# A change to a kernel

A Trainium2 kernel in Tile for eight cores. Each change is traced through the code before it is run; then its result is given, and at the end why.

## The inputs

From the reference program:

~~~python
kernel_name = 'mk_xattn_seq_d1_seqx_r2_2a8985'
def setup_float32(seed: int=0):
    np.random.seed(seed)
    _w = jnp.asarray
    def _rec_inputs():
        import jax
        import jax.numpy as jnp
        _rk = jax.random.key(0)
        x = -0.000125 + 0.9999 * jax.random.normal(jax.random.fold_in(_rk, 1), (8, 1024, 1024), jnp.float32)
        _lenS = 1024 - jax.random.randint(jax.random.fold_in(_rk, 7), (8,), 0, max(1, 1024 // 4) + 1, jnp.int32)
        _lenS2 = 64 - jax.random.randint(jax.random.fold_in(_rk, 8), (8,), 0, max(1, 64 // 4) + 1, jnp.int32)
        _ctx_1024P = jax.random.normal(jax.random.fold_in(_rk, 11), (8, 16, 512), jnp.float32)
        _ctx_1024c = jax.random.dirichlet(jax.random.fold_in(_rk, 511), 0.3 * jnp.ones((16,), jnp.float32), (8, 64))
        _ctx_1024t = jnp.einsum('bsk,bkd->bsd', _ctx_1024c, _ctx_1024P)
        _ctx_1024t = _ctx_1024t * jax.lax.rsqrt(jnp.mean(jnp.square(_ctx_1024t)) + 1e-12) * 0.953939
        ctx_1024 = 4.13588e-05 + 0.999923 * (_ctx_1024t + 0.3 * jax.random.normal(jax.random.fold_in(_rk, 611), (8, 64, 512), jnp.float32))
        return (x, ctx_1024)
    x, ctx_1024 = _rec_inputs()
    def _L0_xattn_setup():
        import jax, jax.numpy as jnp
        import numpy as np
        EPS = 1e-06
        def _rmsnorm(x, w):
            var = jnp.mean(jnp.square(x), axis=-1, keepdims=True)
            return x * jax.lax.rsqrt(var + EPS) * w
        key = jax.random.key(0)
        ks = jax.random.split(key, 6)
        B, N, M = (4, 2048, 1024)
        d_model, memory_dim = (1024, 512)
        hidden_states = jax.random.normal(ks[0], (B, N, d_model), dtype=jnp.float32)
        memory = jax.random.normal(ks[1], (B, M, memory_dim), dtype=jnp.float32)
        W_mem = jax.random.normal(ks[2], (d_model, memory_dim), dtype=jnp.float32) / np.sqrt(memory_dim)
        W_gate = jax.random.normal(ks[3], (d_model, 2 * d_model), dtype=jnp.float32) / np.sqrt(2 * d_model)
        b_gate = jax.random.normal(ks[4], (d_model,), dtype=jnp.float32) * 0.01
        norm_w = jnp.ones((d_model,), dtype=jnp.float32)
        return {'hidden_states': hidden_states, 'memory': memory, 'W_mem': W_mem, 'W_gate': W_gate, 'b_gate': b_gate, 'norm_w': norm_w}
    _L0_xattn_all = _L0_xattn_setup()
    _L0_xattn_in = {k: v for k, v in _L0_xattn_all.items() if k in ('W_mem', 'W_gate', 'b_gate', 'norm_w')}
    del _L0_xattn_all
    return {'x': x, 'ctx_1024': ctx_1024, 'L0_xattn_W_mem': _L0_xattn_in['W_mem'], 'L0_xattn_W_gate': _L0_xattn_in['W_gate'], 'L0_xattn_b_gate': _L0_xattn_in['b_gate'], 'L0_xattn_norm_w': _L0_xattn_in['norm_w']}
def setup_inputs():
    return {k: jnp.asarray(v).astype(jnp.bfloat16) for k, v in setup_float32(0).items()}
~~~

## The kernel

This version passes the check below.

~~~python
import concourse.bass as bass
from concourse import masks, mybir
from concourse.libnrt import get_dma_mask_from_physical, logical_to_physical_core_id
ALL = ("core_a", "core_b", "hbm")
BF = mybir.dt.bfloat16
F32 = mybir.dt.float32
I32 = mybir.dt.int32
ET = mybir.EngineType
AF = mybir.ActivationFunctionType
ALU = mybir.AluOpType
AX = mybir.AxisListType
EPS = 1e-6
CUT = 512
ORDER = (1, 2, 4, 5, 6, 3, 7)
GROUPS = (((1,), (2,), (4,), (5,), (6,), (3,), (7,)), ((1,), (2, 4), (5, 6), (3,), (7,)))
MW_ROWS = (slice(0, 64), slice(64, 128))
MP_ROWS = (slice(64, 128), slice(0, 64))
def input_shard_spec():
    return {
        "x": (ALL, None, None),
        "ctx_1024": ("core_a", None, None),
        "L0_xattn_W_mem": (("core_b", "hbm"), None),
        "L0_xattn_W_gate": ("hbm", None),
        "L0_xattn_b_gate": ("hbm",),
    }
def _peers(arm):
    base = arm.logical - arm.logical % 8
    found = []
    for q in range(8):
        phys = logical_to_physical_core_id(base + q, arm.node_id_4)
        found.append((q, phys, get_dma_mask_from_physical(arm.pa.phys, phys)))
    return found
def _split_masks(peers, n):
    return {q: ((1 << n) - 1) << (n * i) for i, (q, _, _) in enumerate(peers)}
def _single_masks(peers):
    taken = 0
    masks_of = {}
    for q, _, mask in sorted(peers, key=lambda p: bin(p[2]).count("1")):
        free = mask & ~taken
        masks_of[q] = free & -free
        taken |= masks_of[q]
    return [masks_of[q] for q, _, _ in peers]
def _halve(mask):
    bits = [1 << b for b in range(16) if mask >> b & 1]
    return sum(bits[::2]), sum(bits[1::2])
def kernel(tc, ins, outs):
    nc = tc.nc
    x, ctx = ins["x"], ins["ctx_1024"]
    w_mem, w_gate = ins["L0_xattn_W_mem"], ins["L0_xattn_W_gate"]
    b_gate, norm_w = ins["L0_xattn_b_gate"], ins["L0_xattn_norm_w"]
    out = outs[0]
    with (
        tc.sbuf_pool(name="keep", bufs=1) as keep,
        tc.sbuf_pool(name="work", bufs=2) as work,
        tc.psum_pool(name="psum", bufs=1) as psum,
    ):
        def tile(shape, name, dt=BF):
            return keep.tile(shape, dt, name=name)
        lands = [[tile([128, 1024], f"land{t}_{r}") for r in range(1, 8)] for t in range(8)]
        w1t = [tile([128, 4, 8, 128], f"w1t{g}") for g in range(2)]
        mp_own = tile([128, 2, 256], "mp_own")
        mp_far = tile([128, 6, 256], "mp_far")
        mwmp = tile([128, 1024], "mwmp")
        ident = tile([128, 128], "ident")
        warm = tile([128, 128], "warm")
        wms = tile([128, 2, 512], "wms")
        cx = tile([128, 2, 512], "cx")
        w2 = tile([128, 2, 1024], "w2")
        xs = [tile([128, 1024], f"x{t}") for t in range(2)]
        w1 = [keep.tile([128, 1024], BF, tag="ld", bufs=8, name=f"w1_{k}") for k in range(4)]
        bb = tile([128, 256], "bb")
        wb = tile([128, 1024], "wb")
        w2t = tile([128, 8, 256], "w2t")
        wms_t = tile([128, 4, 256], "wms_t")
        cx_t = tile([128, 4, 256], "cx_t")
        power_of = tile([128, 1], "power_of", F32)
        mp_o = tile([128, 8, 64], "mp_o")
        word = tile([128, 1], "word")
        said = tile([128, 1], "said")
        heard = [tile([128, 1], f"heard{k}") for k in range(2)]
        mp_p = tile([128, 4, 2, 64], "mp_p")
        p_mw = tile([64, 4, 256], "p_mw")
        def bank(tag, shape, dt, name):
            return psum.tile(shape, dt, tag=tag, bufs={"g": 4, "mc": 2}.get(tag, 1), name=name)
        with tc.manual_schedule(), tc.collective(
            replica_groups=[list(range(8))],
            shared_outs=[mp_far[:], mwmp[:], w1t[1][:]] + [h[:] for h in heard] + [l[:] for ls in lands for l in ls],
            sems=6 + len(GROUPS[0]) + len(GROUPS[1]),
        ) as cc:
            def exchange(width, n, dst, src, sem, alone=False):
                for arm in tc.SwitchCoreId([ET.Pool], n=128):
                    me = arm.logical % 8
                    first = me // width * width
                    peers = _peers(arm)[first:first + width]
                    if alone:
                        peers = [p for p in peers if p[0] != me]
                    own = _split_masks(peers, n)
                    cc.remote_dma_fused([
                        bass.RemoteDMATransfer(
                            dma_engine_mask=own[q],
                            src=src(q, me),
                            dst=bass.Dst(dst(me, q), rid=arm.pa.rid, pnc=phys % 8, write_sem=sem.sem),
                        )
                        for q, phys, _ in peers
                    ])
                cc.wait_inc(sem, n * (width - alone), acquire=[dst(0, 0) if width == 2 else dst(None, 0)])
            def share_w1(c):
                cols = slice(2 * c, 2 * c + 2)
                exchange(2, 16, lambda me, q: w1t[1][:, cols], lambda q, me: w1t[0][:, cols], cc.sems[2 + c], alone=True)
            def transposes(pt, src, n, base=0):
                for f in range(n):
                    nc.tensor.transpose(pt[:, f, :], src[:, (base + f) * 128:(base + f + 1) * 128], ident[:])
            nc.vector.memset(warm[:], 0.0)
            masks.make_identity(nc, ident[:])
            nc.gpsimd.memset(power_of[:], -0.5)
            cxr = ctx[:, :, :].rearrange("b m e -> (b m) e").rearrange("(j p) e -> p j e", p=128)
            wmr = w_mem[:, :].rearrange("(c p) e -> p c e", p=128)
            nc.sync.dma_start(out=cx[:, 0, :], in_=cxr[:, 0, :])
            nc.scalar.dma_start(out=cx[:, 1, :], in_=cxr[:, 1, :])
            nc.sync.dma_start(out=wms[:, 0, :], in_=wmr[:, 0, :])
            nc.scalar.dma_start(out=wms[:, 1, :], in_=wmr[:, 1, :])
            nc.scalar.dma_start(out=xs[0][:], in_=x[0, 0:128, :])
            def load_w1(k):
                nc.sync.dma_start(out=w1[k][:], in_=w_gate[k * 128:(k + 1) * 128, 0:1024])
            load_w1(0)
            load_w1(1)
            pid = nc.sync.partition_id()
            slot = nc.sync.snap(((pid >> 1) & 1) * 256)
            hi, lo = (pid >> 1) & 1, pid & 1
            near = [nc.sync.snap(1024 + a * 512 + b * 256) for a in (hi, 1 - hi) for b in (lo, 1 - lo)]
            for d, cols in enumerate(near):
                nc.sync.dma_start(out=w2[:, :, 256 * d:256 * d + 256], in_=w_gate[bass.ds(slot, 256), bass.ds(cols, 256)].rearrange("(c p) d -> p c d", p=128))
            pid = nc.vector.partition_id()
            col0 = nc.vector.snap((pid & 3) * 64)
            half0 = nc.vector.snap((pid & 1) * 512)
            half1 = nc.vector.snap(512 - (pid & 1) * 512)
            hi, lo = (pid >> 1) & 1, pid & 1
            chunks = [nc.vector.snap(a * 4 + b * 2) for a in (hi, 1 - hi) for b in (lo, 1 - lo)]
            block0 = nc.vector.snap((pid & 1) * 4)
            block1 = nc.vector.snap(4 - (pid & 1) * 4)
            pid = nc.scalar.partition_id()
            mine = nc.scalar.snap((pid & 1) * 512)
            other = nc.scalar.snap(512 - (pid & 1) * 512)
            def spin(n):
                pw = bank("sc", [128, 128], F32, "pw")
                for _ in range(n):
                    nc.tensor.matmul(pw[:], warm[:], warm[:], start=True, stop=True)
            spin(19)
            for c in range(2):
                pt = bank("g", [128, 4, 128], BF, "pt")
                transposes(pt, cx[:, c, :], 4)
                nc.vector.tensor_copy(cx_t[:, :, c * 128:(c + 1) * 128], pt[:])
            for c in range(2):
                pt = bank("mc", [128, 4, 128], BF, "pt")
                transposes(pt, wms[:, c, :], 4)
                nc.vector.tensor_scalar(wms_t[:, :, c * 128:(c + 1) * 128], pt[:], 0.5, None, ALU.mult)
            for c in range(2):
                pm = bank("g", [128, 256], F32, "pm")
                for e in range(4):
                    nc.tensor.matmul(pm[:], wms_t[:, e, c * 128:(c + 1) * 128], cx_t[:, e, :], start=(e == 0), stop=(e == 3))
                (nc.vector.tensor_copy, nc.scalar.copy)[c](mp_own[:, c, :], pm[:])
            def place_of(me, q):
                if me is None:
                    return mp_far[:]
                d = (me ^ q) & 3
                return mp_far[:, 2 * d - 2:2 * d, :]
            exchange(4, 4, place_of, lambda q, me: mp_own[:], cc.sems[0], alone=True)
            def turn_w1(k):
                pt = bank("mc" if k == 1 else "g", [128, 8, 128], BF, "pt")
                transposes(pt, w1[k], 8)
                (nc.vector.tensor_copy if k % 2 else nc.scalar.copy)(w1t[0][:, k, :, :], pt[:])
            turn_w1(0)
            nc.gpsimd.memset(bb[:, 0:1], 0.0)
            nc.sync.dma_start(out=bb[:], in_=b_gate[bass.ds(slot, 256)].partition_broadcast(128))
            for k in range(2, 4):
                nc.gpsimd.memset(w1[k][:, 0:1], 0.0)
                load_w1(k)
            def transpose_x(t):
                pt = bank("tr", [128, 8, 128], BF, "pt")
                transposes(pt, xs[t], 8)
                xt = work.tile([128, 8, 128], BF, name="xt")
                (nc.scalar.copy if t else nc.vector.tensor_copy)(xt[:], pt[:])
                return xt
            xt = transpose_x(0)
            turn_w1(1)
            share_w1(0)
            nc.gpsimd.memset(xs[1][:, 0:1], 0.0)
            nc.sync.dma_start(out=xs[1][:], in_=x[0, 128:256, :])
            def scores(xt):
                ps = bank("sc", [128, 64], F32, "ps")
                for f in range(8):
                    nc.tensor.matmul(ps[:], xt[:, f, :], mp_o[:, f, :], start=(f == 0), stop=(f == 7))
                return ps
            def peak(ps):
                nm = work.tile([128, 1], F32, name="nm")
                nc.vector.tensor_reduce(nm[:], ps[:], AX.X, ALU.max, negate=True)
                return nm
            def power(ps, nm):
                pe = work.tile([128, 64], F32, name="pe")
                sm = work.tile([128, 1], F32, name="sm")
                nc.scalar.activation(pe[:], ps[:], AF.Exp, bias=nm[:], accum_out=sm[:])
                return pe, sm
            def invert(sm):
                rs = work.tile([128, 1], F32, name="rs")
                nc.vector.reciprocal(rs[:], sm[:])
                return rs
            def share(pe, rs, first=False):
                at = work.tile([128, 2, 64], BF, name="at")
                twice = pe[:].unsqueeze(1).to_broadcast([128, 2, 64])
                if first:
                    nc.vector.tensor_scalar(at[:], twice, rs[:], None, ALU.mult)
                else:
                    nc.scalar.mul(at[:], twice, rs[:])
                return at
            def turn(at):
                pa = bank("sc", [128, 128], BF, "pa")
                nc.tensor.transpose(pa[:], at[:].rearrange("p a b -> p (a b)"), ident[:])
                return pa
            def settle(pa):
                att = work.tile([128, 128], BF, name="att")
                nc.vector.tensor_copy(att[:], pa[:])
                return att
            def gate(pg, xt, h, fs):
                for f in fs:
                    nc.tensor.matmul(pg[:], xt[:, f, :], w1t[h][:, :, f, :], start=(f == 0), stop=False)
            def contexts(pgs, att):
                pcs = []
                for h in range(2):
                    s = slice(512 * h, 512 * h + 512)
                    rows = MW_ROWS[h]
                    nc.tensor.matmul(pgs[h][:].rearrange("p a b -> p (a b)"), att[rows, :], mwmp[rows, s], start=False, stop=True)
                    pc = bank("mc", [128, 512], F32, "pc")
                    rows = MP_ROWS[h]
                    nc.tensor.matmul(pc[:], att[rows, :], mwmp[rows, s], start=True, stop=True)
                    pcs.append(pc)
                return pcs
            def fuse(t, pgs, pcs, ps):
                fu = work.tile([128, 1024], BF, name="fu")
                u = work.tile([128, 1024], BF, name="u")
                sq = work.tile([128, 1024], BF, name="sq", bufs=1)
                ssq = work.tile([128, 2], F32, name="ssq")
                fw = work.tile([128, 1024], BF, name="fw")
                v = work.tile([128, 1], F32, name="v")
                rstd = work.tile([128, 1], F32, name="rstd")
                ths, at = [], None
                for h in range(2):
                    th = work.tile([128, 512], BF, name="th")
                    nc.scalar.activation(th[:], pgs[h][:].rearrange("p a b -> p (a b)"), AF.Tanh, scale=0.5)
                    ths.append(th)
                for h in range(2):
                    nc.vector.scalar_tensor_tensor(u[:, 512 * h:512 * h + 512], ths[h][:], 1.0, pcs[h][:], ALU.add, ALU.mult)
                lo, hi = slice(0, CUT), slice(CUT, 1024)
                nc.vector.tensor_tensor(fu[:, 0:512], u[:, 0:512], xs[t][:, bass.ds(half0, 512)], ALU.add)
                nc.gpsimd.tensor_tensor(fw[:, 0:512], fu[:, 0:512], wb[:, 0:512], ALU.mult)
                nc.vector.tensor_tensor(fu[:, 512:1024], u[:, 512:1024], xs[t][:, bass.ds(half1, 512)], ALU.add)
                nc.scalar.activation(sq[:, lo], fu[:, lo], AF.Square, scale=1.0 / 32.0, accum_out=ssq[:, 0:1])
                if ps is not None:
                    pe, sm = power(ps, peak(ps))
                nc.vector.scalar_tensor_tensor(sq[:, hi], fu[:, hi], 1.0 / 1024.0, fu[:, hi], ALU.mult, ALU.mult, accum_out=ssq[:, 1:2])
                if ps is not None:
                    at = share(pe, invert(sm))
                nc.vector.tensor_scalar(v[:], ssq[:, 0:1], ssq[:, 1:2], EPS, ALU.add, ALU.add)
                if t > 1:
                    nc.gpsimd.tensor_copy(said[:], heard[t % 2][:])
                nc.gpsimd.tensor_tensor(rstd[:], v[:], power_of[:], ALU.pow)
                nc.vector.tensor_tensor(fw[:, 512:1024], fu[:, 512:1024], wb[:, 512:1024], ALU.mult)
                return fw, rstd, at
            def group_of(t, q):
                return next(g for g in GROUPS[t > 0] if q in g)
            def sem_of(t, q):
                place = GROUPS[t > 0].index(group_of(t, q))
                t = t % 2
                return cc.sems[6 + sum(len(GROUPS[k > 0]) for k in range(t)) + place]
            def call(t):
                told = heard[t % 2]
                for arm in tc.SwitchCoreId([ET.Pool], n=128):
                    if arm.logical % 8 == 0:
                        peers = _peers(arm)
                        nc.gpsimd.memset(lands[t][6][:, 0:1], 0.0)
                        nc.gpsimd.tensor_copy(word[:], lands[t][6][:, 0:1])
                        cc.remote_dma_fused([
                            bass.RemoteDMATransfer(
                                dma_engine_mask=m, src=word[:],
                                dst=bass.Dst(told[:], rid=arm.pa.rid, pnc=phys % 8, write_sem=cc.sems[4 + t % 2].sem),
                            )
                            for (q, phys, _), m in zip(peers, _single_masks(peers))
                        ])
                cc.wait_inc(cc.sems[4 + t % 2], 1, acquire=[told[:]])
            def finish(t, fw, rstd):
                ot = work.tile([128, 1024], BF, name="ot", bufs=3)
                nc.vector.tensor_scalar(ot[:], fw[:], rstd[:], None, ALU.mult)
                rows = slice(t * 128, (t + 1) * 128)
                for arm in tc.SwitchCoreId([ET.Pool, ET.SP], n=128):
                    peers = _peers(arm)
                    me = arm.logical % 8
                    root = peers[0][1]
                    if me == 0:
                        nc.sync.dma_start(out=out[0, rows, :], in_=ot[:])
                        for q in ORDER:
                            group = group_of(t, q)
                            if q == group[0]:
                                n = sum(bin(get_dma_mask_from_physical(peers[p][1], root)).count("1") for p in group)
                                cc.wait_inc(sem_of(t, q), n, acquire=[lands[t][p - 1][:] for p in group])
                            nc.sync.dma_start(out=out[q, rows, :], in_=lands[t][q - 1][:])
                    else:
                        sem = sem_of(t, me)
                        if me % 2:
                            masks_of = _halve(peers[0][2])
                            cc.remote_dma_fused([
                                bass.RemoteDMATransfer(
                                    dma_engine_mask=masks_of[h],
                                    src=ot[:, 512 * h:512 * h + 512],
                                    dst=bass.Dst(lands[t][me - 1][:, 512 - 512 * h:1024 - 512 * h], rid=arm.pa.rid, pnc=root % 8, write_sem=sem.sem),
                                )
                                for h in range(2)
                            ])
                        else:
                            cc.remote_dma(
                                lands[t][me - 1][:], ot[:], remote_sem=sem,
                                pid=root % 8, routing_id=arm.pa.rid, dma_engine_mask=peers[0][2],
                            )
            def pair():
                return [bank("g", [128, 4, 128], F32, "pg") for _ in range(2)]
            def gate_part(pg, xt, h, i):
                for f in range(8):
                    nc.tensor.matmul(pg[:, 2 * i:2 * i + 2, :], xt[:, f, :], w1t[h][:, 2 * i:2 * i + 2, f, :], start=(f == 0 and i == 0), stop=False)
            def turn_w2(i):
                pt = bank("tr" if i else "g", [128, 4, 2, 128], BF, "pt")
                for f in range(4):
                    for c in range(2):
                        nc.tensor.transpose(pt[:, f, c, :], w2[:, c, (4 * i + f) * 128:(4 * i + f + 1) * 128], ident[:])
                (nc.scalar.copy, nc.vector.tensor_copy)[i](w2t[:, 4 * i:4 * i + 4, :], pt[:].rearrange("p f c n -> p f (c n)"))
            turn_w2(0)
            pgs = pair()
            for f in range(8):
                nc.tensor.matmul(pgs[0][:, 0, :], xt[:, f, :], w1t[0][:, 0, f, :], start=(f == 0), stop=False)
            turn_w2(1)
            for f in range(8):
                nc.tensor.matmul(pgs[0][:, 1, :], xt[:, f, :], w1t[0][:, 1, f, :], start=False, stop=False)
            for d, chunk in enumerate(chunks):
                src = mp_far[:, 2 * d - 2:2 * d, :] if d else mp_own[:]
                nc.vector.tensor_scalar(mp_o[:, bass.ds(chunk, 2), :], src[:, :, bass.ds(col0, 64)], 1.0 / 16.0, None, ALU.mult)
            for i, block in enumerate((block1, block0)):
                nc.vector.tensor_scalar(mp_p[:, :, i, :], mp_o[:, bass.ds(block, 4), :], 16.0, None, ALU.mult)
            def memory_part(pm, j, fs):
                for f in fs:
                    src = mp_far[:, f - 2, :] if f > 1 else mp_own[:, f, :]
                    nc.tensor.matmul(pm[:], src[:, j * 128:(j + 1) * 128], w2t[:, f, :], start=(f == 0), stop=(f == 7))
                if f == 7:
                    for i in range(2):
                        s = slice(64 * i, 64 * i + 64)
                        nc.vector.scalar_tensor_tensor(p_mw[:, 2 * j + i, :], pm[s, :], 2.0, bb[s, :], ALU.mult, ALU.add)
            def slot_of(me, q):
                if me is None:
                    return mwmp[:]
                h = (me ^ q) & 1
                o = 512 * h + (me >> 1 & 1) * 256
                return mwmp[MW_ROWS[h], o:o + 256]
            pms = [bank("mc", [128, 256], F32, "pm") for _ in range(2)]
            for j in range(2):
                memory_part(pms[j], j, range(2))
            memory_part(pms[0], 0, range(2, 8))
            turn_w1(2)
            turn_w1(3)
            share_w1(1)
            memory_part(pms[1], 1, range(2, 8))
            exchange(4, 4, slot_of, lambda q, me: p_mw[:, q % 4, :], cc.sems[1])
            nc.gpsimd.memset(wb[:, 0:1], 0.0)
            for t in range(2, 8):
                xs.append(keep.tile([128, 1024], BF, tag="ld", bufs=8, name=f"x{t}"))
                nc.gpsimd.memset(xs[t][:, 0:1], 0.0)
                nc.sync.dma_start(out=xs[t][:], in_=x[0, t * 128:(t + 1) * 128, :])
            gate_part(pgs[1], xt, 1, 0)
            ps = scores(xt)
            pe, sm = power(ps, peak(ps))
            nc.scalar.dma_start(out=wb[:, 0:512], in_=norm_w[bass.ds(mine, 512)].partition_broadcast(128))
            nc.scalar.dma_start(out=wb[:, 512:1024], in_=norm_w[bass.ds(other, 512)].partition_broadcast(128))
            at = share(pe, invert(sm), first=True)
            pt = bank("g", [128, 4, 128], BF, "pt")
            for f in range(4):
                nc.tensor.transpose(pt[:, f, :], mp_p[:, f, :, :].rearrange("p a b -> p (a b)"), ident[:])
            for h in range(2):
                rows, s = MP_ROWS[h], slice(512 * h, 512 * h + 512)
                nc.vector.tensor_copy(mwmp[rows, s], pt[rows].rearrange("p f c -> p (f c)"))
            gate_part(pgs[0], xt, 0, 1)
            att = settle(turn(at))
            nxt = transpose_x(1)
            gate_part(pgs[1], xt, 1, 1)
            pcs = contexts(pgs, att)
            for t in range(1, 8):
                xt = nxt
                ps = scores(xt)
                fw, rstd, at = fuse(t - 1, pgs, pcs, ps)
                pgs = pair()
                gate(pgs[0], xt, 0, range(8))
                if t < 7:
                    nxt = transpose_x(t + 1)
                n = 4 if t < 7 else 6
                gate(pgs[1], xt, 1, range(n))
                pa = turn(at)
                finish(t - 1, fw, rstd)
                if t > 1:
                    call(t - 2)
                att = settle(pa)
                gate(pgs[1], xt, 1, range(n, 8))
                pcs = contexts(pgs, att)
            fw, rstd, _ = fuse(7, pgs, pcs, None)
            finish(7, fw, rstd)
~~~

## The check

Each version is built for the chip and then run in the instruction-level simulator with its race detector on. The run must end, and the outputs must be finite and agree with the reference within bounds. A version can fail by a data race, a semaphore race, a deadlock, NaN or inf, wrong values, a read of memory that it has not written, or a refusal by the build. The simulator fills memory that was never written with NaN and refuses most reads of bytes that still belong to an earlier tile. Tile gives a tile its slot at its first write; tiles of one tag take their slots in the order in which the code first writes them, while other ready work may be reordered; a deadlock over slots is found when the kernel is built.

## Change 1, to the kernel above

~~~diff
--- before.py
+++ after.py
@@ -77,7 +77,7 @@
         mp_o = tile([128, 8, 64], "mp_o")
         word = tile([128, 1], "word")
         said = tile([128, 1], "said")
-        heard = [tile([128, 1], f"heard{k}") for k in range(2)]
+        heard = [tile([128, 1], f"heard{k}") for k in range(6)]
         mp_p = tile([128, 4, 2, 64], "mp_p")
         p_mw = tile([64, 4, 256], "p_mw")
         def bank(tag, shape, dt, name):
@@ -85,7 +85,7 @@
         with tc.manual_schedule(), tc.collective(
             replica_groups=[list(range(8))],
             shared_outs=[mp_far[:], mwmp[:], w1t[1][:]] + [h[:] for h in heard] + [l[:] for ls in lands for l in ls],
-            sems=6 + len(GROUPS[0]) + len(GROUPS[1]),
+            sems=7 + len(GROUPS[0]) - 1 + len(GROUPS[1]) - 1 + 3,
         ) as cc:
             def exchange(width, n, dst, src, sem, alone=False):
                 for arm in tc.SwitchCoreId([ET.Pool], n=128):
@@ -261,31 +261,33 @@
                     at = share(pe, invert(sm))
                 nc.vector.tensor_scalar(v[:], ssq[:, 0:1], ssq[:, 1:2], EPS, ALU.add, ALU.add)
                 if t > 1:
-                    nc.gpsimd.tensor_copy(said[:], heard[t % 2][:])
+                    nc.gpsimd.tensor_copy(said[:], heard[t - 2][:])
                 nc.gpsimd.tensor_tensor(rstd[:], v[:], power_of[:], ALU.pow)
                 nc.vector.tensor_tensor(fw[:, 512:1024], fu[:, 512:1024], wb[:, 512:1024], ALU.mult)
                 return fw, rstd, at
             def group_of(t, q):
                 return next(g for g in GROUPS[t > 0] if q in g)
             def sem_of(t, q):
-                place = GROUPS[t > 0].index(group_of(t, q))
-                t = t % 2
-                return cc.sems[6 + sum(len(GROUPS[k > 0]) for k in range(t)) + place]
+                groups = GROUPS[t > 0]
+                place = groups.index(group_of(t, q))
+                if place == len(groups) - 1:
+                    return cc.sems[7 + t % 3]
+                return cc.sems[10 + (len(GROUPS[0]) - 1 if t % 2 else 0) + place]
             def call(t):
-                told = heard[t % 2]
+                told = heard[t]
                 for arm in tc.SwitchCoreId([ET.Pool], n=128):
                     if arm.logical % 8 == 0:
                         peers = _peers(arm)
-                        nc.gpsimd.memset(lands[t][6][:, 0:1], 0.0)
-                        nc.gpsimd.tensor_copy(word[:], lands[t][6][:, 0:1])
+                        nc.gpsimd.memset(lands[t][2][:, 0:1], 0.0)
+                        nc.gpsimd.tensor_copy(word[:], lands[t][2][:, 0:1])
                         cc.remote_dma_fused([
                             bass.RemoteDMATransfer(
                                 dma_engine_mask=m, src=word[:],
-                                dst=bass.Dst(told[:], rid=arm.pa.rid, pnc=phys % 8, write_sem=cc.sems[4 + t % 2].sem),
+                                dst=bass.Dst(told[:], rid=arm.pa.rid, pnc=phys % 8, write_sem=cc.sems[4 + t % 3].sem),
                             )
                             for (q, phys, _), m in zip(peers, _single_masks(peers))
                         ])
-                cc.wait_inc(cc.sems[4 + t % 2], 1, acquire=[told[:]])
+                cc.wait_inc(cc.sems[4 + t % 3], 1, acquire=[told[:]])
             def finish(t, fw, rstd):
                 ot = work.tile([128, 1024], BF, name="ot", bufs=3)
                 nc.vector.tensor_scalar(ot[:], fw[:], rstd[:], None, ALU.mult)
~~~

### Trace

1. The diff, hunk by hunk.
 - `heard` grows from 2 to 6 tiles of [128, 1] BF. All of them enter `shared_outs` through `[h[:] for h in heard]`.
 - `sems=` goes from 6+7+5 = 18 to 7+6+4+3 = 20.
 - In `fuse`, the Pool copy into `said` reads `heard[t - 2]`.
 - `sem_of`: the last group uses `cc.sems[7 + t % 3]`; the others use `10 + (6 if t odd else 0) + place`.
 - `call`: `told = heard[t]`; the memset and the copy into `word` touch `lands[t][2]` instead of `lands[t][6]`; the call semaphore is `4 + t % 3`.

2. Space. Kept tiles, bytes per partition: lands 56·2048 = 114688; w1t 16384; mp_own 1024; mp_far 3072; mwmp 2048; ident and warm 512; wms and cx 4096; w2 4096; x0 and x1 4096; tag `ld` 16384; bb 512; wb 2048; w2t 4096; wms_t and cx_t 4096; power_of 32; mp_o 1024; word and said 64; heard 6·32 = 192; mp_p 1024; p_mw 2048. The sum is 181536. Work tiles: xt 4096, six small tags 384, pe 512, at 512, att 512, fu 4096, u 4096, sq 2048, fw 4096, th 2048, ot 6144, together 28544. The total is 210080. The Trainium skill's SBUF page gives about 208 KiB usable, so about 2,750 bytes remain. Growth is 128 bytes.

3. Indices.
 - `call(t - 2)` runs for loop t = 2..7, so calls 0..5, and `heard[0..5]` exist.
 - `fuse(t)` with t = 2..7 reads `heard[0..5]`. `fuse(2)` runs in loop trip 3, and `call(0)` was written in trip 2; `fuse(7)` follows the loop, and `call(5)` stands in trip 7. Each `heard[k]` is therefore written and acquired under that name before its read.
 - Semaphores: 0, 1 and 2, 3 for exchanges; 4..6 for calls; 7..9 for last groups. Even rounds use 10..15 at t = 0 (places 0..5) and 10..13 afterwards; odd rounds use 16..19. The highest index is 19, and 20 are declared. No two uses overlap.

4. Does the earlier call still cover the ordinary group semaphores? Root's loop `for q in ORDER` visits 1, 2, 4, 5, 6, 3, 7. `lands[t][2]` belongs to q = 3, which is its own group in both tables: place 5 at t = 0, place 3 later. The memset must follow `nc.sync.dma_start(out=out[q, rows, :], in_=lands[t][q - 1][:])` for q = 3, because it overwrites bytes that this DMA reads. That DMA is issued on SP after the waits for 1, 2, 4, 5, 6 and 3. These waits stand on the issuing sequencer: the Trainium skill's DMA page says that DMA engines do not wait on semaphores and that any wait happens on the sequencer before dispatch. Call 0 therefore follows the waits on 10..15, and only then can round 2 raise 10..13. For example, semaphore 11 is raised by core 2 in round 0 and by cores 2 and 4 in round 2. All of the latter run after `said` reads `heard[0]`, then `rstd`, then `ot`, then the send. Odd rounds 1, 3, 5, 7 on 16..19 behave alike.

5. The call no longer follows core 7's wait. Can core 7 raise a semaphore whose earlier wait is still open? Round 0 uses 7, round 1 uses 8, round 2 uses 9, and round 3 returns to 7. Core 7's round 3 send needs `fuse(3)`, which reads `heard[1]`, written by `call(1)`. Root's `call(1)` follows the SP DMA of `lands[1][2]`, and SP issues that after all of `finish(0)`, including the wait on semaphore 7. Middle trip: round 5 uses 9; it needs `call(3)`, which lies after `finish(2)`'s last wait. Last trip: round 7 uses 8; it needs `call(5)`, after `finish(4)`'s wait on 8. A rotation of two would have left round 2 unordered with round 0's core 7 wait; three supplies the missing round.

6. Can root raise a call semaphore before a receiver has met the previous wait on it? Semaphore 4 serves calls 0 and 3.
 - Cores 1 to 6: `call(3)` requires their round 3 landings, sent after `heard[1]`. Each has also read `heard[0]` in `fuse(2)`, earlier in Pool's stream and ahead of its `ot`. Their waits for call 0 are met.
 - Core 7: its round 3 landing is not awaited. Its round 2 landing is, because SP passes the q = 7 wait of `finish(2)` before issuing round 3's copies. Core 7's round 2 `ot` follows its read of `heard[0]`, hence its wait for call 0.
 - Core 0: its own Pool read `heard[0]` in `fuse(2)`, before `call(3)`.
 Calls 1/4 on 5 and 2/5 on 6 repeat this, so each wait of one increment meets its own call.

7. Data in `heard`. Earlier, `heard[t % 2]` was written twice or more per slot; now each of the six is written once remotely and read once. Nothing overwrites a value before its read, and no core writes these tiles locally. A [128, 1] BF copy on Pool in SBUF is the same kind of operand as before.

8. Data in `lands[t][2]`. Core 3 is odd, so two fused transfers write columns 512:1024 and 0:512, split by `_halve(peers[0][2])`. The wait's n counts the bits of the same mask, so both halves have landed at the acquire. The memset of column 0 comes after the output DMA has read it, so no zero reaches `out[3]`. Nobody uses `lands[t][2]` after the call, since each t has its own tiles. `lands[t][6]` loses its memset and keeps its remote write, its acquire and its DMA read.

9. Neighbours on Pool. `word` is rewritten by each call while the previous call's remote DMA may still read it. Consecutive calls meet there in either version, through a local write that depends on the earlier send; Tile tracks that write-after-read. Moving the gate from core 7's landing to core 3's does not remove this dependence, since core 7's round 1 landing implied nothing about call 0's send.

10. Could a cycle of waits arise? Root's call t needs landings of round t from cores 1..6, and those need only call t-2. The call now waits for fewer landings. Rounds 0 and 1 need no call. No cycle forms.

11. Weighing. The riskiest new access is core 7's reuse of semaphore `7 + t % 3` and of its call semaphore, no longer covered by the same round. SP's order, with round t's q = 7 wait before the q = 3 copy of round t+1, closes both. Space, indices and data also close. The forecast is a pass; what remains is how the builder treats the acquires inside the arms.

Verdict before the run: it passes the check (chance of passing: 90 in 100).

### Result

The version passed the check.

## Why change 1 passed

A near version failed with a data race:

~~~text
concourse.bass_interp.WorkerRaceCondition: Worker process crashed during simulation: 8 (exit code 1)
Worker 8 raised bass_rust.RaceCondition: Multi-core race on heard0_184: prior op issued by core 7, current op issued by core 0 (detected on core 7)
WRITE(heard0_184) without proper synchronization with prior op READ(heard0_184) which is core 7 Pool instruction #26, but this WRITE is only synchronized with core 7 Pool instructions through #24.
Prior Instruction I-1929 :  PL TensorCopy wait:S[collective_4_88]>=1 out=[dt.bfloat16@said_183_set:[[1, 128], [1, 1]]] in=[dt.bfloat16@heard0_184_set:[[1, 128], [1, 1]]]  update:S[Pool_88]++1 layer=timed_kernel
[cut]
~~~

From that version to this one (the hunks that bear on the fault; one other is left out):

~~~diff
--- before.py
+++ after.py
@@ -78,5 +78,5 @@
         word = tile([128, 1], "word")
         said = tile([128, 1], "said")
-        heard = [tile([128, 1], f"heard{k}") for k in range(2)]
+        heard = [tile([128, 1], f"heard{k}") for k in range(6)]
         mp_p = tile([128, 4, 2, 64], "mp_p")
         p_mw = tile([64, 4, 256], "p_mw")
@@ -262,5 +262,5 @@
                 nc.vector.tensor_scalar(v[:], ssq[:, 0:1], ssq[:, 1:2], EPS, ALU.add, ALU.add)
                 if t > 1:
-                    nc.gpsimd.tensor_copy(said[:], heard[t % 2][:])
+                    nc.gpsimd.tensor_copy(said[:], heard[t - 2][:])
                 nc.gpsimd.tensor_tensor(rstd[:], v[:], power_of[:], ALU.pow)
                 nc.vector.tensor_tensor(fw[:, 512:1024], fu[:, 512:1024], wb[:, 512:1024], ALU.mult)
@@ -272,8 +272,8 @@
                 place = groups.index(group_of(t, q))
                 if place == len(groups) - 1:
-                    return cc.sems[6 + t % 3]
-                return cc.sems[9 + (len(GROUPS[0]) - 1 if t % 2 else 0) + place]
+                    return cc.sems[7 + t % 3]
+                return cc.sems[10 + (len(GROUPS[0]) - 1 if t % 2 else 0) + place]
             def call(t):
-                told = heard[t % 2]
+                told = heard[t]
                 for arm in tc.SwitchCoreId([ET.Pool], n=128):
                     if arm.logical % 8 == 0:
@@ -284,9 +284,9 @@
                             bass.RemoteDMATransfer(
                                 dma_engine_mask=m, src=word[:],
-                                dst=bass.Dst(told[:], rid=arm.pa.rid, pnc=phys % 8, write_sem=cc.sems[4 + t % 2].sem),
+                                dst=bass.Dst(told[:], rid=arm.pa.rid, pnc=phys % 8, write_sem=cc.sems[4 + t % 3].sem),
                             )
                             for (q, phys, _), m in zip(peers, _single_masks(peers))
                         ])
-                cc.wait_inc(cc.sems[4 + t % 2], 1, acquire=[told[:]])
+                cc.wait_inc(cc.sems[4 + t % 3], 1, acquire=[told[:]])
             def finish(t, fw, rstd):
                 ot = work.tile([128, 1024], BF, name="ot", bufs=3)
~~~

The place most easily broken is core 0's remote write of `told`. Its gate is now the memset of `lands[t][2]`, which follows the output DMA of core 3's rows. `cc.wait_inc` itself holds no engine; that SP DMA carries the wait. In SP's order, round t's core 3 DMA comes after round t-1's core 7 DMA but before round t's.

So call 2 proves only that core 7 sent round 1. Core 7 reads the word of call 0 later, in `fuse(2)`. In the near version both calls wrote `heard[t % 2]`. The message shows core 0's WRITE of heard0 ordered only through core 7's Pool #24, while the READ into `said` is #26. The write is likely call 2's and #24 likely belongs to core 7's round 1 work; the message names neither.

Here `told = heard[t]` gives each of the six calls its own tile, and `heard[t - 2]` is its one reader. The call semaphore returns after three calls: call 3 follows core 7's round 2 landing, which follows that read. The original kernel's gate, `lands[t][6]`, was core 7's own landing of the same round, and that protected two slots there.

The deciding rule comes from the message: a remote write must be ordered after the receiver's earlier read.

On a chip. No chip run of this version is shown, and a pass in the simulator leaves that open.

The trace in hindsight. The forecast was right. Step 7 decided the data side: six tiles, each written once remotely and read once. Step 6 decided the call semaphore, by core 7's round 2 landing before call 3. Step 5 did the same for 7 to 9. Recounted: 20 semaphores, highest index 19; 181536 + 28544 = 210080 bytes, about 2,750 left. Step 7 did not say that two slots would race with core 7's read; the near run supplies that. Step 9 left the reuse of `word` to Tile's tracking without tracing it; the pass settles that for the simulator, as it does step 11's doubt about acquires inside the arms.

To carry over. When a release signal is moved to an earlier landing, recount for the core no longer awaited which of its reads the signal still proves done, and check every reused remote tile and semaphore against that older round.
